# A change to a kernel

A Trainium2 kernel in raw Bass. Each change is traced through the code before it is run; then its result is given, and at the end why.

## The inputs

From the reference program:

~~~python
kernel_name = 'mk_conv_preact_d1_conv_nhwc384_839e98'
_drawn_inputs = setup_inputs
def setup_inputs(seed: int = 0):
    np.random.seed(seed)
    _w = jnp.asarray
    def _rec_inputs():
        import jax
        import jax.numpy as jnp
        _gk = jax.random.key(seed)
        x = -0.000357 + 1 * jax.random.normal(jax.random.fold_in(_gk, 1), (16, 56, 56, 384), jnp.float32)
        return x
    x = _rec_inputs()
    def _L0_conv_setup():
        import jax, jax.numpy as jnp
        import numpy as np
        WS = 7
        HEADS = 12
        HEAD_DIM = 32
        EMBED = 384
        SHIFTED = True
        DISP = WS // 2
        N = WS * WS
        NEG = float('-inf')
        def _shift_masks():
            ul = np.zeros((N, N), np.float32)
            ul[-DISP * WS:, :-DISP * WS] = NEG
            ul[:-DISP * WS, -DISP * WS:] = NEG
            lr = np.zeros((WS, WS, WS, WS), np.float32)
            lr[:, -DISP:, :, :-DISP] = NEG
            lr[:, :-DISP, :, -DISP:] = NEG
            lr = lr.reshape(N, N)
            return (ul, lr)
        def _rel_indices():
            idx = np.array([[x, y] for x in range(WS) for y in range(WS)])
            rel = idx[None, :, :] - idx[:, None, :] + WS - 1
            return rel
        key = jax.random.key(seed)
        k1, k2, k3, k4, k5 = jax.random.split(key, 5)
        B, H, W = (16, 56, 56)
        x = jax.random.normal(k1, (B, H, W, EMBED), jnp.float32)
        w_qkv = jax.random.normal(k2, (3 * HEADS * HEAD_DIM, EMBED), jnp.float32) * 0.02
        pos_emb = jax.random.normal(k3, (2 * WS - 1, 2 * WS - 1), jnp.float32)
        w_out = jax.random.normal(k4, (EMBED, HEADS * HEAD_DIM), jnp.float32) * 0.02
        b_out = jax.random.normal(k5, (EMBED,), jnp.float32) * 0.02
        return {'x': x, 'w_qkv': w_qkv, 'pos_emb': pos_emb, 'w_out': w_out, 'b_out': b_out}
    _L0_conv_all = _L0_conv_setup()
    _L0_conv_in = {k: v for k, v in _L0_conv_all.items() if k in ('w_qkv', 'pos_emb', 'w_out', 'b_out', )}
    del _L0_conv_all
    return {
        "x": x,
        "L0_conv_w_qkv": _L0_conv_in["w_qkv"],
        "L0_conv_pos_emb": _L0_conv_in["pos_emb"],
        "L0_conv_w_out": _L0_conv_in["w_out"],
        "L0_conv_b_out": _L0_conv_in["b_out"],
    }
def setup_inputs(seed=0):
    import zlib
    import numpy as np
    out = dict(_drawn_inputs(seed))
    spreads = {}
    factors = {'L0_conv_b_out': 2.851}
    for name, (base, spread) in spreads.items():
        noise = np.random.default_rng([zlib.crc32(name.encode()), seed]).standard_normal(out[name].shape)
        drawn = base * np.exp(spread * noise) if base else spread * noise
        out[name] = jnp.asarray(drawn.astype(out[name].dtype))
    for name, factor in factors.items():
        out[name] = (out[name] * factor).astype(out[name].dtype)
    return out
~~~

## The kernel

This version passes the check below. Parts that the changes do not touch are left out, as marked.

~~~python
from contextlib import ExitStack
import numpy as np
import concourse.bass as bass
from concourse import mybir
B, H, W, C = 16, 56, 56, 384
WS, HEADS, HD = 7, 12, 32
DISP = WS // 2
N = WS * WS
NW = W // WS
ROWS = B * (H // WS)
PAIRS = NW // 2
PT = 2 * N
RT = NW * N
PAD = 64
KC = C // 128
GROUPS = 32
GC = C // GROUPS
EPS = 1e-5
HH = HEADS // 2
TALL = WS - DISP
BIG = 1e30
SP_, SLABS, ST = 112, 4, 7
HALVES = 2 * SLABS
IMG_ROWS = H // WS
LAST = ROWS // 2 - 1
CONSTS = [("ident", 128), ("perm_in", 2 * PT), ("perm_out", 256), ("flip", 128), ("mask_rows", 512),
# ... lines 27 to 32 left out
CONST_COLS = _at
BIAS_K = 64 + N + 5
def place(kind, r, wc):
    if kind == 0:
        return r * 2 * WS + wc
    return wc * TALL + r if r < TALL else 2 * WS * TALL + wc * DISP + (r - TALL)
def constants():
    t = {n: np.zeros((128, k), np.float32) for n, k in CONSTS}
# ... lines 41 to 43 left out
    for kind in range(2):
# ... lines 45 to 62 left out
    t["pick"][m0 + 3], t["pick"][m0 + 4] = BIG * low, BIG * ~low
    t["pick_scale"][:m0, 0] = 1
    t["pick_scale"][m0:, 1] = 1
    rows = t["mask_rows"].reshape(128, 4, 2, PAD)
    mask = t["mask"].reshape(2, PAD, 4, N)
    for bottom in range(2):
        for edge in range(2):
            kind = 2 * bottom + edge
            rows[m0, kind, :, N:] = -1
            if edge:
                rows[m0 + 1, kind, 1, :N] = -1.0 * ~right
                rows[m0 + 2, kind, 1, :N] = -1.0 * right
                mask[1, :N, kind] -= BIG * (right[:, None] != right[None, :])
            if bottom:
                rows[m0 + 3, kind, :, :N] = -1.0 * ~low
                rows[m0 + 4, kind, :, :N] = -1.0 * low
                mask[:, :N, kind] -= BIG * (low[:, None] != low[None, :])
    half = np.arange(128) // PAD
    t["same_window"][:] = -1.0 * (half[:, None] == half[None, :])
    ch = np.arange(C).reshape(KC, 128).T
    t["group"][:] = (ch[:, :, None] // GC == np.arange(GROUPS)).reshape(128, -1)
    t["mean_of"][:] = 1.0 / (SP_ * HALVES)
    t["ones"][:] = 1.0
    return np.concatenate([t[n] for n, _ in CONSTS], axis=1)
def need(eng, sem, value):
    if isinstance(value, int) and value <= 0:
        return
    eng.wait_ge(sem, value)
FILL = [([("q", 0), ("k", 0)], [("q", 1)]),
        ([("k", 1), ("q", 2)], [("k", 2)]),
        ([("v", 0)], [("x", 0), ("v", 1)]),
        ([("x", 1), ("v", 2), ("x", 2)], [("v", 3)])]
ROW_UNITS = [u for a, b in FILL for u in a + b]
STAT = {5: ("mean", 0), 6: ("var", 0)}
STAT_KINDS = ("mean", "var")
FZ, FZ_VAR = 22, 7
BS_MADE, SC_MADE = 13, 18
BN_AT = [7, 7, 6, 6, 6, 0, 0, 0]
def step_units(k):
    first, second = FILL[k % 4]
    return first + ([STAT[k]] if k in STAT else []), second
UNITS = sum(len(a) + len(b) for a, b in map(step_units, range(8)))
PRO_UNITS = 12 + 2 + 2 + 3 + 13
def unit_at(k, kind, i):
    n = sum(len(a) + len(b) for a, b in map(step_units, range(k)))
    a, b = step_units(k)
    return n + (a + b).index((kind, i))
ROW_FIRST = PRO_UNITS - 13
def v_unit(n, odd, p):
    if isinstance(n, int) and n == 0 and odd == 0:
        return ROW_FIRST + ROW_UNITS.index(("v", p))
    k = (0 if odd else 4) + (2 if p < 2 else 3)
    return PRO_UNITS + UNITS * (n if odd else n - 1) + unit_at(k, "v", p)
def build(nc, x, w_qkv, pos, w_out, b_out, const, y):
    fp32, f16, bf16, i32 = mybir.dt.float32, mybir.dt.float16, mybir.dt.bfloat16, mybir.dt.int32
    ALU, ACT, AX = mybir.AluOpType, mybir.ActivationFunctionType, mybir.AxisListType
    RMAX = bass.bass_isa.ReduceOp.max
    xt = x.rearrange("b h (e s) c -> b (h e) s c", s=SLABS * ST)
    ctx = ExitStack()
    with ctx:
        def sb(name, shape, dt):
            return ctx.enter_context(nc.sbuf_tensor(name, shape, dt))
        def sem(name):
            return ctx.enter_context(nc.semaphore(name))
        cst = sb("cst", [128, CONST_COLS], fp32)
        def const_of(name, rows=128):
            a, b = CONST_AT[name]
            return cst[0:rows, a:b]
        ident = const_of("ident")
        perm_in = const_of("perm_in", PT).rearrange("p (k n) -> p k n", k=2)
        perm_out = const_of("perm_out").rearrange("p (k n) -> p k n", k=2)
        mask_c = const_of("mask").rearrange("p (k n) -> p k n", k=4)
        group = const_of("group").rearrange("p (c g) -> p c g", c=KC)
        wnat = sb("wnat", [128, 9, C], fp32)
        wonat = sb("wonat", [128, 3, C], fp32)
# ... lines 138 to 196 left out
        ps_sa = ctx.enter_context(nc.psum_tensor("ps_sa", [128, 2, 512], fp32))
        ps_st = ctx.enter_context(nc.psum_tensor("ps_st", [128, 2, 512], fp32))
        ps_pv = ctx.enter_context(nc.psum_tensor("ps_pv", [128, 512], fp32))
        ps_post = ctx.enter_context(nc.psum_tensor("ps_post", [128, 512], fp32))
        ps_pj = [ctx.enter_context(nc.psum_tensor(f"ps_pj{i}", [128, 512], fp32)) for i in range(2)]
# ... lines 202 to 240 left out
        STACK = 24 * 16
        LOADS = (2 * 3 + 4) * 16
        STORES = [32, 32, 32, 64]
        def unit_count(n, k, kind, i):
            return PRO_UNITS + UNITS * n + unit_at(k, kind, i) + 1
        def hi_index(n, k, kind, i):
            before = 10 + 20 * n + 10 * (k // 4)
            return before + [u for u in ROW_UNITS if u[0] != "x"].index((kind, i))
        def x_units(n, k, c):
            return 6 + 6 * n + 3 * (k // 4) + c
        def x_free(n, odd):
            if isinstance(n, int) and n == 0 and not odd:
                return ROW_FIRST + ROW_UNITS.index(("v", PAIRS - 1)) + 1
            return unit_count(n if odd else n - 1, 3 if odd else 7, "v", PAIRS - 1)
        def move_row(eng, dram_, tile_of, sems, pair, load, at):
            na, nb = TALL, DISP
# ... lines 257 to 276 left out
        def rows_of(n, odd):
            first = 2 * WS * (n & 3) + WS * odd
            after = 2 * WS * ((n + 1) & 3) if odd else first + WS
            return (n >> 2) & (B - 1), first + DISP, after
        def bias_kind(n, odd, pair):
            edge = 1 if pair == PAIRS - 1 else 0
            if not odd:
                return edge
            return (((n & 3) + 1) >> 2) * 2 + edge
        block = ctx.enter_context(nc.Block())
        @block.sync
        def _(sp):
# ... lines 289 to 292 left out
            def slab(img, s):
                sp.dma_start(sx[:, :, :], xt[img, :, s * ST:(s + 1) * ST, :]).then_inc(s_slab, 16)
# ... lines 295 to 302 left out
            def load_row(n, odd):
                at = rows_of(n, odd)
                for p in range(PAIRS):
                    move_row(sp, x, xs[:, odd, p, :], s_load[odd], p, True, at)
            load_row(0, 0)
            load_row(0, 1)
            for s in range(1, SLABS):
                sp.wait_ge(s_bn, s)
                slab(0, s)
            sp.wait_ge(s_bn, SLABS)
            slab(1, 0)
            sp.wait_ge(s_bn, SLABS + 1)
            slab(1, 1)
            def reach(sem, value):
                if not (isinstance(value, int) and value <= 0):
                    sp.wait_ge(sem, value)
                    sp.sem_inc(s_reached, 1)
            def stack_row(b, done_units, free):
                reach(s_pjr, done_units)
                reach(s_st, free)
                for part, (qp, kp) in enumerate(((qkh, qkh), (qkl, qkh), (qkh, qkl))):
                    for g in range(4):
                        rows = slice(32 * g, 32 * g + 32)
                        to = slice(32 * part, 32 * part + 32)
                        sp.dma_start(qst[to, b, g, :, :], qp[rows, 0:KC, :]).then_inc(s_stack[b], 16)
                        sp.dma_start(kst[to, b, g, :, :], kp[rows, KC:2 * KC, :]).then_inc(s_stack[b], 16)
            stack_row(0, ROW_FIRST + 6, 0)
            def step(n, first=False, last=False):
                for k in range(8):
                    odd, p, t = k // 4, k % 4, 8 * n + k
                    if p == 1 and not last:
                        reach(s_xb, 8 * n + 4 * odd + 4)
                        reach(s_pj, ROW_FIRST + 13 if first and odd else
                             (ROW_FIRST if first else unit_count(n - 1, 4 * odd + 3, "x", 2)))
                        load_row(n + 1, odd)
                    if p == 2 and not (last and odd):
                        stack_row(1 - odd, unit_count(n, 4 * odd + 1, "k", 2), 8 * n + 4 * odd)
                    if k == 5 and not last:
                        m = n + 2
                        reach(s_bn, SLABS + 2 + n)
                        slab_at = (m & 3) * ST
                        img = ((m >> 2) + 1) & (B - 1)
                        sp.dma_start(sx[:, :, :], xt[img, :, bass.ds(slab_at, ST), :]).then_inc(s_slab, 16)
                    if not (first and k < 3):
                        store(t - 3, n, k - 3)
            def store(t, n, j):
                reach(s_fin, t + 1)
                if j < 0:
                    n, j = n - 1, j + 8
                at = rows_of(n, j // 4)
                move_row(sp, y, xb[:, j, :], s_store[j], j % 4, False, at)
            step(0, first=True)
            with nc.sync.Fori(1, LAST) as n:
                step(n)
            step(LAST, last=True)
            for j in range(5, 8):
                store(8 * LAST + j, LAST, j)
            for j in range(8):
                sp.wait_ge(s_store[j], STORES[j % 4] * (LAST + 1))
        @block.gpsimd
        def _(pool):
            nc.gpsimd.memset(bn[:, :], 0.0).then_inc(s_init, 1)
# ... lines 365 to 373 left out
            nc.gpsimd.partition_all_reduce(gmax[:, :], amax[:, :], 128, RMAX).then_inc(s_gmax, 1)
            def x_low(unit, index, slot, b, c, used):
                pool.wait_ge(s_pjr, unit)
                pool.wait_ge(s_xh, index + 1)
                need(pool, s_pj, used)
                nc.gpsimd.tensor_tensor(xl[:, b, c, :, 0:N], xn[:, slot, :, :], xh[:, b, c, :, 0:N],
                                        ALU.subtract).then_inc(s_xl, 1)
            def residual(t, n, j, first=False):
                if j >= 8:
                    n, j = n + 1, j - 8
                pool.wait_ge(s_load[j // 4], LOADS * (n + 1))
                need(pool, s_store[j], STORES[j % 4] * n)
                nc.gpsimd.tensor_tensor(xb[:, j, :], xs[:, j // 4, j % 4, :], bout[:, :], ALU.add).then_inc(s_xb, 1)
            for c in range(KC):
                x_low(ROW_FIRST - KC + c + 1, c, c % 2, 0, c, 0)
            for c in range(KC):
                x_low(ROW_FIRST + ROW_UNITS.index(("x", c)) + 1, KC + c, (KC + c) % 2, 1, c, 0)
            pool.wait_ge(s_pjr, 14)
            for j in range(3):
                residual(j, 0, j)
            def split_probabilities(t, x_lows):
                pool.wait_ge(s_dm, t + 2 if not isinstance(t, int) else min(t + 2, 8 * (LAST + 1)))
                pool.wait_ge(s_xl, x_lows)
                pool.wait_ge(s_ph, t + 1)
                need(pool, s_pv, t)
                nc.gpsimd.tensor_tensor(pl[PAD:, :, PAD:PAD + N], pf[PAD:, :, :], ph[PAD:, :, PAD:PAD + N],
                                        ALU.subtract).then_inc(s_pl[1], 1)
            def step(n, first=False, last=False):
                for k in range(8):
                    t = 8 * n + k
                    if not (first and k < 2):
                        x_before = [0, 0, 0, 1, 3, 3, 3, 4][k]
                        split_probabilities(t - 2, 6 + 6 * n + (min(x_before, 3) if last else x_before))
                        pool.wait_ge(s_pl[1], t - 1)
                    if not (last and k + 3 >= 8):
                        residual(t + 3, n, k + 3, first)
                    pool.wait_ge(s_ml, t + 1)
                    need(pool, s_st, t - 1)
                    nc.gpsimd.tensor_tensor(
                        dm[:, k % 2, :, :],
                        const_of("eye").unsqueeze(1).broadcast_to([128, 2 * HEADS, N]),
                        m2[:, k % 2, :, :].rearrange("p a h -> p (a h)").unsqueeze(2).broadcast_to([128, 2 * HEADS, N]),
                        ALU.mult).then_inc(s_dm, 1)
                    for kind, c in step_units(k)[0] + step_units(k)[1]:
                        if kind == "x" and not (last and k >= 4):
                            x_low(unit_count(n, k, "x", c), x_units(n, k, c), (k // 4 + c) % 2, k // 4, c,
                                  x_free(n, k // 4))
            step(0, first=True)
            with nc.gpsimd.Fori(1, LAST) as n:
                step(n)
            step(LAST, last=True)
            split_probabilities(8 * (LAST + 1) - 2, 6 * LAST + 9)
            split_probabilities(8 * (LAST + 1) - 1, 6 * LAST + 9)
        @block.scalar
        def _(act):
            def high(unit, kind, i, b, p_free, stack_sem, stack_need, bank):
                act.wait_ge(s_pj, unit)
                if kind == "v":
                    need(act, s_pv, p_free)
                    nc.scalar.activation(vh[:, b, i, :, 0:HD], ps_pj[bank][:, 0:C].rearrange("p (h d) -> p h d", h=HEADS),
                                         ACT.Copy).then_inc(s_hi, 1)
                else:
                    need(act, stack_sem, stack_need)
                    nc.scalar.activation(qkh[:, (KC if kind == "k" else 0) + i, :], ps_pj[bank][:, 0:RT],
                                         ACT.Copy).then_inc(s_hi, 1)
            def x_high(unit, slot, b, c, used):
                act.wait_ge(s_pjr, unit)
                need(act, s_pj, used)
                nc.scalar.activation(xh[:, b, c, :, 0:N], xn[:, slot, :, :], ACT.Copy).then_inc(s_xh, 1)
            act.wait_ge(s_init, 8)
            for c in range(KC):
                x_high(ROW_FIRST - KC + c + 1, c % 2, 0, c, 0)
            u = ROW_FIRST
            for kind, i in ROW_UNITS:
                if kind == "x":
                    x_high(u + 1, (KC + i) % 2, 1, i, 0)
                else:
                    high(u + 1, kind, i, 0, 0, None, 0, u % 2)
                u += 1
            def units(n, k, part, first, last):
                base = PRO_UNITS + UNITS * n
                odd = k // 4
                for kind, i in step_units(k)[part]:
                    j = unit_at(k, kind, i)
                    if kind in STAT_KINDS:
                        continue
                    if kind == "x":
                        x_high(base + j + 1, (odd + i) % 2, odd, i, x_free(n, odd))
                    else:
                        high(base + j + 1, kind, i, 1 - odd, 8 * n + 4 * odd - 4 + i + 1,
                             s_stack[odd], STACK * (n + 1), j % 2)
            def step(n, first=False, last=False):
                for k in range(8):
                    t = 8 * n + k
                    if not (first and k < 3):
                        attended_high(t - 3)
                    if not (last and k >= 4):
                        units(n, k, 0, first, last)
                    if not (first and k < 1):
                        probabilities(t - 1)
                    if not (last and k >= 4):
                        units(n, k, 1, first, last)
            def attended_high(t):
                act.wait_ge(s_at, t + 1)
                need(act, s_out, t)
                nc.scalar.activation(ath[:, :, :], at_out[:, :, 0:PT], ACT.Copy).then_inc(s_ah, 1)
            def probabilities(t):
                act.wait_ge(s_st, t + 1)
                for w in range(2):
                    need(act, s_pl[w], t)
                nc.scalar.activation(pf[:, :, :].rearrange("p (a h) n -> p a (h n)", a=2), ps_st[:, :, 0:HH * N], ACT.Exp,
                                     scale=sc[:, 0:1])
                need(act, s_pv, t)
                for w in range(2):
                    rows = slice(w * PAD, (w + 1) * PAD)
                    e = nc.scalar.activation(
                        ph[rows, :, w * PAD:w * PAD + N].rearrange("p (a h) n -> p a h n", a=2),
                        ps_st[rows, :, 0:HH * N].rearrange("p a (h n) -> p a h n", h=HH), ACT.Exp, scale=sc[rows, 0:1])
                e.then_inc(s_ph, 1)
            act.wait_ge(s_pre, SC_MADE)
            step(0, first=True)
            with nc.scalar.Fori(1, LAST) as n:
                step(n)
            step(LAST, last=True)
            end = 8 * (LAST + 1)
            attended_high(end - 3)
            probabilities(end - 1)
            attended_high(end - 2)
            attended_high(end - 1)
        @block.vector
        def _(dve):
            made = [0]
            def pre(ins):
                made[0] += 1
                ins.then_inc(s_pre, 1)
                dve.wait_ge(s_pre, made[0])
# ... lines 510 to 515 left out
            dve.wait_ge(s_gmax, 1)
            pre(nc.vector.tensor_scalar(gmax[:, 0:2], gmax[:, 0:2], 2.0 ** -20, None, ALU.max))
            pre(nc.vector.tensor_scalar(p2[:, 0:2].bitcast(i32), gmax[:, 0:2].bitcast(i32), 0x7F800000, None, ALU.bitwise_and))
            pre(nc.vector.reciprocal(sg[:, 0:2], p2[:, 0:2]))
            pre(nc.vector.scalar_tensor_tensor(sc[:, 0:1], p2[:, 0:1], HD ** -0.5, p2[:, 0:1], ALU.mult, ALU.mult))
            pre(nc.vector.scalar_tensor_tensor(sc[:, 1:2], sg[:, 0:1], HD ** 0.5, sg[:, 0:1], ALU.mult, ALU.mult))
            pre(nc.vector.tensor_tensor(sc[:, 2:3], p2[:, 0:1], p2[:, 1:2], ALU.mult))
            pre(nc.vector.tensor_scalar(gmax[:, 2:3], gmax[:, 2:3], sc[:, 1:2], 2.0 ** -60, ALU.mult, ALU.max))
            pre(nc.vector.tensor_scalar(p2[:, 2:3].bitcast(i32), gmax[:, 2:3].bitcast(i32), 0x7F800000, None, ALU.bitwise_and))
            pre(nc.vector.reciprocal(sg[:, 2:3], p2[:, 2:3]))
            pre(nc.vector.tensor_scalar(bs[:, :], bn[:, :], sc[:, 1:2], None, ALU.mult))
            assert made[0] == BS_MADE
            pre(nc.vector.tensor_scalar(bd[:, :], bs[:, :], sg[:, 2:3], None, ALU.mult))
            pre(nc.vector.tensor_copy(bhi[:, :], bd[:, :]))
            pre(nc.vector.tensor_tensor(blo[:, :], bd[:, :], bhi[:, :], ALU.subtract))
            pre(nc.vector.tensor_copy(bt[:, :, :].rearrange("p a b -> p (a b)"), const_of("mask_rows")))
            for w in range(2):
                cols = slice(w * PAD, w * PAD + N)
                for part, at in ((bhi, 0), (blo, 64)):
                    nc.vector.tensor_copy(bt[at:at + N, :, cols],
                                          part[at:at + N, :].unsqueeze(1).broadcast_to([N, 4, N])).then_inc(s_bias, 1)
            ps_ = const_of("pick_scale")
            pre(nc.vector.scalar_tensor_tensor(rscale[:, :], ps_[:, 0:1], p2[:, 2:3], ps_[:, 1:2], ALU.mult, ALU.add))
            nc.vector.tensor_scalar(rb[:, :, :], const_of("pick").unsqueeze(1).broadcast_to([128, HH, N]),
                                    rscale[:, 0:1], None, ALU.mult).then_inc(s_bias, 1)
            nc.vector.tensor_copy(blk[:, :], const_of("same_window")).then_inc(s_bias, 1)
            assert made[0] == SC_MADE
            u = 0
            for kind in ("w", "o"):
                for c in range(KC):
                    for a in range(3 if kind == "w" else 1):
# ... lines 547 to 549 left out
                        dve.wait_ge(s_pj, u + 1)
                        nc.vector.tensor_scalar(hi_[:, c, cols], ps_pj[u % 2][:, 0:C], s, None, ALU.mult).then_inc(s_cast, 1)
                        dve.wait_ge(s_cast, u + 1)
                        nc.vector.scalar_tensor_tensor(lo_[:, c, cols], ps_pj[u % 2][:, 0:C], s, hi_[:, c, cols],
# ... lines 554 to 562 left out
            def measure(slab_slot, groups, done):
                for g in groups:
                    last = nc.vector.bn_stats(st6[:, slab_slot, g, :], sx[:, :, g * GC:(g + 1) * GC])
                if done:
                    last.then_inc(s_bn, 1)
            def stat_sums():
                nc.vector.tensor_reduce(red1[:, :], st6[:, :, :, 1:5:3].rearrange("p s g e -> p g s e"), AX.XY,
                                        ALU.add).then_inc(s_fz, 1)
                nc.vector.tensor_reduce(red2[:, :], st6[:, :, :, 2:6:3].rearrange("p s g e -> p g s e"), AX.XY,
                                        ALU.add).then_inc(s_fz, 1)
# ... lines 573 to 587 left out
            def stat_var(unit, bank):
                dve.wait_ge(s_pj, unit)
                nc.vector.tensor_scalar(varb[:, :], ps_pj[bank][:, 0:GROUPS], EPS, None, ALU.add).then_inc(s_pjr, 1)
                dve.wait_ge(s_pjr, unit)
                nc.vector.tensor_copy(rs2[:, :], varb[:, :]).then_inc(s_fz, 1)
            def stat_coef(slot, base, i):
                v, y = varb[:, :], rs0[:, :]
                if i == 0:
                    ins = nc.vector.tensor_scalar(rs1[:, :].bitcast(i32), v.bitcast(i32), 1, None, ALU.logical_shift_right)
                elif i == 1:
                    ins = nc.vector.tensor_scalar(y.bitcast(i32), rs1[:, :].bitcast(i32), -1.0, float(0x5F3759DF),
# ... lines 599 to 615 left out
                ins.then_inc(s_fz, 1)
            def stat_step(slot, base, i):
                dve.wait_ge(s_fz, base + FZ_VAR + i)
                stat_coef(slot, base, i)
# ... lines 620 to 626 left out
            for i in range(15):
                stat_step(0, 0, i)
            u += 2
            dve.wait_ge(s_slab, 16 * (SLABS + 1))
            measure(0, range(GROUPS), True)
            dve.wait_ge(s_fz, FZ)
            def x_norm(unit, bank, index, slot, img, c):
                dve.wait_ge(s_pj, unit)
                need(dve, s_xh, index - 1)
                need(dve, s_xl, index - 1)
                nc.vector.tensor_scalar(xn[:, slot, :, :].rearrange("p w n -> p (w n)"), ps_pj[bank][:, 0:RT],
                                        coef[:, img, c:c + 1], coef[:, img, KC + c:KC + c + 1],
                                        ALU.subtract, ALU.mult).then_inc(s_pjr, 1)
            def low(bank, hi, kind, i, b, p_free, stack_sem, stack_need):
                dve.wait_ge(s_hi, hi)
                if kind == "v":
                    need(dve, s_pv, p_free)
                    nc.vector.tensor_tensor(vl[:, b, i, :, :], ps_pj[bank][:, 0:C].rearrange("p (h d) -> p h d", h=HEADS),
                                            vh[:, b, i, :, 0:HD], ALU.subtract).then_inc(s_pjr, 1)
                else:
                    need(dve, stack_sem, stack_need)
                    a = (KC if kind == "k" else 0) + i
                    nc.vector.tensor_tensor(qkl[:, a, :], ps_pj[bank][:, 0:RT], qkh[:, a, :], ALU.subtract).then_inc(s_pjr, 1)
# ... lines 650 to 652 left out
            h = 0
            for kind, i in ROW_UNITS:
                if kind == "x":
                    x_norm(u + 1, u % 2, KC + i, (KC + i) % 2, 0, i)
                else:
                    low(u % 2, h + 1, kind, i, 0, 0, None, 0)
                    h += 1
                u += 1
            assert u == PRO_UNITS
            def units(n, k, part, first):
                base, odd = PRO_UNITS + UNITS * n, k // 4
                for kind, i in step_units(k)[part]:
                    j = unit_at(k, kind, i)
                    if kind == "x":
                        if i == 0:
                            dve.wait_ge(s_fz, FZ * (n + 1))
                        x_norm(base + j + 1, j % 2, x_units(n, k, i), (odd + i) % 2, (n + 1) >> 2, i)
                    elif kind == "mean":
                        stat_mean(base + j + 1, j % 2, FZ * (n + 1))
                    elif kind == "var":
                        stat_var(base + j + 1, j % 2)
                    else:
                        low(j % 2, hi_index(n, k, kind, i) + 1, kind, i, 1 - odd,
                            8 * n + 4 * odd - 4 + i + 1, s_stack[odd], STACK * (n + 1))
            def logits(t, n, k):
                dve.wait_ge(s_sa, t + 1)
                bias = bc[:, bias_kind(n, k // 4, k % 4), :]
                nc.vector.tensor_tensor(lg[:, :, :, :], ps_sa[:, :, 0:HH * N].rearrange("p a (h n) -> p a h n", h=HH),
                                        bias.unsqueeze(1).unsqueeze(1).broadcast_to([128, 2, HH, N]),
                                        ALU.add).then_inc(s_lg, 1)
            def attended_low(t):
                dve.wait_ge(s_ah, t + 1)
                need(dve, s_out, t)
                nc.vector.tensor_tensor(atl[:, :, :], at_out[:, :, 0:PT], ath[:, :, :], ALU.subtract).then_inc(s_al, 1)
            def maxima(t, k):
                dve.wait_ge(s_lg, t + 1)
                nc.vector.tensor_reduce(mx[:, k % 2, :], lg[:, :, :, :].rearrange("p a h n -> p (a h) n"), AX.X,
                                        ALU.max).then_inc(s_mx, 1)
            def maxima_high(t, k):
                dve.wait_ge(s_mx, t + 1)
                need(dve, s_dm, t - 1)
                nc.vector.tensor_copy(m2[:, k % 2, 0, :], mx[:, k % 2, :]).then_inc(s_mh, 1)
            def maxima_low(t, k):
                dve.wait_ge(s_mh, t + 1)
                nc.vector.tensor_tensor(m2[:, k % 2, 1, :], mx[:, k % 2, :], m2[:, k % 2, 0, :], ALU.subtract).then_inc(s_ml, 1)
            def invert(t):
                dve.wait_ge(s_pv, t + 1)
                nc.vector.reciprocal(rv[:, :], pv_out[:, :, HD]).then_inc(s_rv, 1)
            def normalize(t):
                dve.wait_ge(s_rv, t + 1)
                need(dve, s_at, t)
                nc.vector.tensor_tensor(av[:, :, :], pv_out[:, :, 0:HD], rv[:, :].unsqueeze(2).broadcast_to([128, HEADS, HD]),
                                        ALU.mult).then_inc(s_av, 1)
            def output(t, j):
                dve.wait_ge(s_out, t + 1)
                dve.wait_ge(s_xb, t + 1)
                nc.vector.scalar_tensor_tensor(xb[:, j % 8, :], ps_post[0:PT, 0:C], sc[0:PT, 2:3], xb[:, j % 8, :],
                                               ALU.mult, ALU.add).then_inc(s_fin, 1)
            def split_probabilities(t):
                dve.wait_ge(s_ph, t + 1)
                need(dve, s_pv, t)
                nc.vector.tensor_tensor(pl[0:PAD, :, 0:N], pf[0:PAD, :, :], ph[0:PAD, :, 0:N],
                                        ALU.subtract).then_inc(s_pl[0], 1)
            def step(n, first=False, last=False):
                measured = 0
                for k in range(8):
                    t = 8 * n + k
                    def between(i):
                        i += 10 * (k - 6) - 5
                        if not last and 0 <= i < 15:
                            stat_step(((n + 1) >> 2) + 1, FZ * (n + 1), i)
                    logits(t, n, k)
                    between(0)
                    if not (first and k < 3):
                        attended_low(t - 3)
                    between(1)
                    maxima(t, k)
                    between(2)
                    if not last and k == 0:
                        dve.wait_ge(s_slab, 16 * (SLABS + 2 + n))
                    if not last and BN_AT[k]:
                        measure((n + 1) & 3, range(measured, measured + BN_AT[k]), measured + BN_AT[k] == GROUPS)
                        measured += BN_AT[k]
                    if not last and k == 5:
                        dve.wait_ge(s_bn, SLABS + 2 + n)
                        stat_sums()
                    maxima_high(t, k)
                    between(3)
                    if not (last and k >= 4):
                        units(n, k, 0, first)
                    between(4)
                    maxima_low(t, k)
                    if not (first and k < 2):
                        invert(t - 2)
                    between(5)
                    if not (first and k < 2):
                        normalize(t - 2)
                    between(6)
                    if not (first and k < 3):
                        output(t - 3, k - 3)
                    between(7)
                    if not (first and k < 1):
                        split_probabilities(t - 1)
                    between(8)
                    if not (last and k >= 4):
                        units(n, k, 1, first)
                    between(9)
            step(0, first=True)
            with nc.vector.Fori(1, LAST) as n:
                step(n)
            step(LAST, last=True)
            end = 8 * (LAST + 1)
            attended_low(end - 3)
            invert(end - 2)
            normalize(end - 2)
            output(end - 3, 5)
            split_probabilities(end - 1)
            attended_low(end - 2)
            invert(end - 1)
            normalize(end - 1)
            output(end - 2, 6)
            attended_low(end - 1)
            output(end - 1, 7)
        @block.tensor
        def _(pe):
            mm = nc.tensor.matmul
            def bank_free(unit):
                need(pe, s_pjr, unit - 2)
            pe.wait_ge(s_const, 16 * (4 + 2 * N))
            u = 0
            for kind in ("w", "o"):
                for c in range(KC):
                    for a in range(3 if kind == "w" else 1):
                        bank_free(u + 1)
                        for i in range(3):
# ... lines 788 to 798 left out
            def stat_unit(kind, unit, bank, fz):
                bank_free(unit)
                pe.wait_ge(s_fz, fz)
                mm(ps_pj[bank][:, 0:GROUPS], const_of("mean_of", SP_), (red1 if kind == "mean" else red4)[:, :],
                   start=True, stop=True).then_inc(s_pj, 1)
# ... lines 804 to 806 left out
            def x_unit(unit, bank, b, c, loaded):
                bank_free(unit)
                pe.wait_ge(s_load[b], loaded)
                for p in range(PAIRS):
                    m = nc.tensor.transpose(ps_pj[bank][:, p * PT:(p + 1) * PT], xs[:, b, p, c * 128:(c + 1) * 128],
                                            perm_in[:, 1 if p == PAIRS - 1 else 0, :])
                m.then_inc(s_pj, 1)
# ... lines 814 to 828 left out
            for c in range(KC):
                x_unit(u + 1, u % 2, 0, c, LOADS)
                u += 1
            for kind, i in ROW_UNITS:
                if kind == "x":
                    x_unit(u + 1, u % 2, 1, i, LOADS)
                else:
                    project_unit(u + 1, u % 2, kind, i, 0, KC)
                u += 1
            def units(n, k, part, last):
                base, odd = PRO_UNITS + UNITS * n, k // 4
                for kind, i in step_units(k)[part]:
                    j = unit_at(k, kind, i)
                    if kind == "x":
                        x_unit(base + j + 1, j % 2, odd, i, LOADS * (n + (1 if last else 2)))
                    elif kind in STAT_KINDS:
                        stat_unit(kind, base + j + 1, j % 2, FZ * (n + 1) + (2 if kind == "mean" else 6))
                    else:
                        project_unit(base + j + 1, j % 2, kind, i, 1 - odd, 6 * n + 6 + 3 * odd)
            def score_blocks(out, b, p, hh, transposed, **flags):
                for hi in range(HH):
                    c, g = divmod(hh * HH + hi, 4)
                    for w in range(2):
                        cols = slice((2 * p + w) * N, (2 * p + w + 1) * N)
                        q_, k_ = qst[0:96, b, g, c, cols], kst[0:96, b, g, c, cols]
                        a, r = (k_, q_) if transposed else (q_, k_)
                        m = mm(out[w * PAD:w * PAD + N, hh, hi * N:(hi + 1) * N], a, r, **flags)
                return m
            def scores(t, n, k):
                odd, p = k // 4, k % 4
                if p == 0:
                    pe.wait_ge(s_stack[odd], STACK * (n + 1))
                need(pe, s_lg, t)
                for hh in range(2):
                    m = score_blocks(ps_sa, odd, p, hh, False, start=True, stop=True)
                m.then_inc(s_sa, 1)
            def transposed_scores(t, n, k):
                odd, p = k // 4, k % 4
                pe.wait_ge(s_dm, t + 1)
                need(pe, s_ph, t)
                kind = bias_kind(n, odd, p)
                for hh in range(2):
                    out = ps_st[:, hh, 0:HH * N]
                    mm(out, bt[0:BIAS_K, kind, :], rb[0:BIAS_K, :, :].rearrange("p h n -> p (h n)"),
                       start=True, stop=False, skip_group_check=True)
                    for part in range(2):
                        h0 = part * HEADS + hh * HH
                        mm(out, blk[:, :], dm[:, k % 2, h0:h0 + HH, :].rearrange("p h n -> p (h n)"),
                           start=False, stop=False, skip_group_check=True)
                    m = score_blocks(ps_st, odd, p, hh, True, start=False, stop=True, skip_group_check=True)
                m.then_inc(s_st, 1)
            def attend(t, n, k):
                odd, p = k // 4, k % 4
                for w in range(2):
                    pe.wait_ge(s_pl[w], t + 1)
                pe.wait_ge(s_pjr, v_unit(n, odd, p) + 1)
                need(pe, s_av, t)
                for h in range(HEADS):
                    mm(pv_out[:, h, :], ph[:, h, :], vh[:, odd, p, h, :], start=True, stop=False, skip_group_check=True)
                    mm(pv_out[:, h, 0:HD], ph[:, h, :], vl[:, odd, p, h, :], start=False, stop=False, skip_group_check=True)
                    m = mm(pv_out[:, h, :], pl[:, h, :], vh[:, odd, p, h, :], start=False, stop=True, skip_group_check=True)
                m.then_inc(s_pv, 1)
            def transpose_attended(t, k):
                pe.wait_ge(s_av, t + 1)
                need(pe, s_fin, t)
                for c in range(KC):
                    m = nc.tensor.transpose(at_out[:, c, :],
                                            av[:, 4 * c:4 * c + 4, :].rearrange("p h d -> p (h d)"),
                                            perm_out[:, 1 if k % 4 == PAIRS - 1 else 0, :])
                m.then_inc(s_at, 1)
            def project_out(t):
                pe.wait_ge(s_al, t + 1)
                for c in range(KC):
                    for n_, (a, w) in enumerate(((ath, woh), (ath, wol), (atl, woh))):
                        m = mm(ps_post[0:PT, 0:C], a[:, c, :], w[:, c, :], start=c == 0 and n_ == 0,
                               stop=c == KC - 1 and n_ == 2)
                m.then_inc(s_out, 1)
            def back(n, k, lag):
                return (n, k - lag) if k >= lag else (n - 1, k - lag + 8)
            def step(n, first=False, last=False):
                for k in range(8):
                    t = 8 * n + k
                    scores(t, n, k)
                    if not (first and k < 3):
                        transpose_attended(t - 3, k - 3 + 8)
                    if not (last and k >= 4):
                        units(n, k, 0, last)
                    if not (first and k < 2):
                        attend(t - 2, *back(n, k, 2))
                    if not (first and k < 1):
                        transposed_scores(t - 1, *back(n, k, 1))
                    if not (first and k < 3):
                        project_out(t - 3)
                    if not (last and k >= 4):
                        units(n, k, 1, last)
            pe.wait_ge(s_init, 8)
            pe.wait_ge(s_zero, 1)
            pe.wait_ge(s_bias, 6)
            step(0, first=True)
            with nc.tensor.Fori(1, LAST) as n:
                step(n)
            step(LAST, last=True)
            end = 8 * (LAST + 1)
            transpose_attended(end - 3, 5)
            attend(end - 2, LAST, 6)
            transposed_scores(end - 1, LAST, 7)
            project_out(end - 3)
            transpose_attended(end - 2, 6)
            attend(end - 1, LAST, 7)
            project_out(end - 2)
            transpose_attended(end - 1, 7)
            project_out(end - 1)
def kernel(x, L0_conv_w_qkv, L0_conv_pos_emb, L0_conv_w_out, L0_conv_b_out):
    import concourse.bacc as bacc
    from concourse.bass_utils import run_bass_kernel_spmd
    arrays = {"x": x, "w_qkv": L0_conv_w_qkv, "pos": L0_conv_pos_emb, "w_out": L0_conv_w_out,
              "b_out": L0_conv_b_out, "tables": constants()}
    arrays = {f"in_{k}": np.ascontiguousarray(v) for k, v in arrays.items()}
    nc = bacc.Bacc("TRN2", target_bir_lowering=False, num_devices=1)
    args = [nc.dram_tensor(k, a.shape, mybir.dt.from_np(a.dtype), kind="ExternalInput").ap() for k, a in arrays.items()]
    out = nc.dram_tensor("out", (B, H, W, C), mybir.dt.float32, kind="ExternalOutput").ap()
    build(nc, *args, out)
    r = run_bass_kernel_spmd(nc, [arrays], core_ids=[0])
    return r.results[0]["out"]
~~~

## The check

Each version is built for the chip and then run in the instruction-level simulator with its race detector on. The run must end, and the outputs must be finite and agree with the reference within bounds. A version can fail by a data race, a semaphore race, a deadlock, NaN or inf, wrong values, a read of memory that it has not written, or a refusal by the build. The simulator fills memory that was never written with NaN and refuses most reads of bytes that still belong to an earlier tile.

## Change 1, to the kernel above

~~~diff
--- before.py
+++ after.py
@@ -88,25 +88,26 @@
     if isinstance(value, int) and value <= 0:
         return
     eng.wait_ge(sem, value)
-FILL = [([("q", 0), ("k", 0)], [("q", 1)]),
-        ([("k", 1), ("q", 2)], [("k", 2)]),
-        ([("v", 0)], [("x", 0), ("v", 1)]),
-        ([("x", 1), ("v", 2), ("x", 2)], [("v", 3)])]
-ROW_UNITS = [u for a, b in FILL for u in a + b]
+FILL = [([("q", 0)], [("k", 0)], [("q", 1)]),
+        ([("k", 1)], [("q", 2)], [("k", 2)]),
+        ([("v", 0)], [("x", 0), ("x", 1)], [("v", 1)]),
+        ([("x", 2)], [("v", 2)], [("v", 3)])]
+ROW_UNITS = [u for parts in FILL for part in parts for u in part]
 STAT = {5: ("mean", 0), 6: ("var", 0)}
 STAT_KINDS = ("mean", "var")
 FZ, FZ_VAR = 22, 7
 BS_MADE, SC_MADE = 13, 18
 BN_AT = [7, 7, 6, 6, 6, 0, 0, 0]
 def step_units(k):
-    first, second = FILL[k % 4]
-    return first + ([STAT[k]] if k in STAT else []), second
-UNITS = sum(len(a) + len(b) for a, b in map(step_units, range(8)))
+    first, second, third = FILL[k % 4]
+    return first, second + ([STAT[k]] if k in STAT else []), third
+def all_units(ks):
+    return [u for k in ks for part in step_units(k) for u in part]
+UNITS = len(all_units(range(8)))
 PRO_UNITS = 12 + 2 + 2 + 3 + 13
 def unit_at(k, kind, i):
-    n = sum(len(a) + len(b) for a, b in map(step_units, range(k)))
-    a, b = step_units(k)
-    return n + (a + b).index((kind, i))
+    return len(all_units(range(k))) + all_units([k]).index((kind, i))
+X_TICK = [next(k for k in range(4) if ("x", c) in all_units([k])) for c in range(KC)]
 ROW_FIRST = PRO_UNITS - 13
 def v_unit(n, odd, p):
     if isinstance(n, int) and n == 0 and odd == 0:
@@ -333,7 +334,7 @@
                     if p == 1 and not last:
                         reach(s_xb, 8 * n + 4 * odd + 4)
                         reach(s_pj, ROW_FIRST + 13 if first and odd else
-                             (ROW_FIRST if first else unit_count(n - 1, 4 * odd + 3, "x", 2)))
+                             (ROW_FIRST if first else unit_count(n - 1, 4 * odd + X_TICK[2], "x", 2)))
                         load_row(n + 1, odd)
                     if p == 2 and not (last and odd):
                         stack_row(1 - odd, unit_count(n, 4 * odd + 1, "k", 2), 8 * n + 4 * odd)
@@ -402,8 +403,8 @@
                 for k in range(8):
                     t = 8 * n + k
                     if not (first and k < 2):
-                        x_before = [0, 0, 0, 1, 3, 3, 3, 4][k]
-                        split_probabilities(t - 2, 6 + 6 * n + (min(x_before, 3) if last else x_before))
+                        x_before = sum(u[0] == "x" for u in all_units(range(min(k, 4) if last else k)))
+                        split_probabilities(t - 2, 6 + 6 * n + x_before)
                         pool.wait_ge(s_pl[1], t - 1)
                     if not (last and k + 3 >= 8):
                         residual(t + 3, n, k + 3, first)
@@ -414,7 +415,7 @@
                         const_of("eye").unsqueeze(1).broadcast_to([128, 2 * HEADS, N]),
                         m2[:, k % 2, :, :].rearrange("p a h -> p (a h)").unsqueeze(2).broadcast_to([128, 2 * HEADS, N]),
                         ALU.mult).then_inc(s_dm, 1)
-                    for kind, c in step_units(k)[0] + step_units(k)[1]:
+                    for kind, c in all_units([k]):
                         if kind == "x" and not (last and k >= 4):
                             x_low(unit_count(n, k, "x", c), x_units(n, k, c), (k // 4 + c) % 2, k // 4, c,
                                   x_free(n, k // 4))
@@ -450,10 +451,10 @@
                 else:
                     high(u + 1, kind, i, 0, 0, None, 0, u % 2)
                 u += 1
-            def units(n, k, part, first, last):
+            def units(n, k, parts):
                 base = PRO_UNITS + UNITS * n
                 odd = k // 4
-                for kind, i in step_units(k)[part]:
+                for kind, i in sorted([u for part in parts for u in step_units(k)[part]], key=lambda u: u[0] == "x"):
                     j = unit_at(k, kind, i)
                     if kind in STAT_KINDS:
                         continue
@@ -468,11 +469,11 @@
                     if not (first and k < 3):
                         attended_high(t - 3)
                     if not (last and k >= 4):
-                        units(n, k, 0, first, last)
+                        units(n, k, (0, 1))
                     if not (first and k < 1):
                         probabilities(t - 1)
                     if not (last and k >= 4):
-                        units(n, k, 1, first, last)
+                        units(n, k, (2,))
             def attended_high(t):
                 act.wait_ge(s_at, t + 1)
                 need(act, s_out, t)
@@ -715,19 +716,23 @@
                                         ALU.subtract).then_inc(s_pl[0], 1)
             def step(n, first=False, last=False):
                 measured = 0
+                steps = iter(range(15) if not last else ())
+                def between():
+                    i = next(steps, None) if k >= 6 else None
+                    if i is not None:
+                        stat_step(((n + 1) >> 2) + 1, FZ * (n + 1), i)
                 for k in range(8):
                     t = 8 * n + k
-                    def between(i):
-                        i += 10 * (k - 6) - 5
-                        if not last and 0 <= i < 15:
-                            stat_step(((n + 1) >> 2) + 1, FZ * (n + 1), i)
+                    if k == 7:
+                        between()
                     logits(t, n, k)
-                    between(0)
+                    if k == 7:
+                        between()
                     if not (first and k < 3):
                         attended_low(t - 3)
-                    between(1)
+                    if k == 7:
+                        between()
                     maxima(t, k)
-                    between(2)
                     if not last and k == 0:
                         dve.wait_ge(s_slab, 16 * (SLABS + 2 + n))
                     if not last and BN_AT[k]:
@@ -736,27 +741,36 @@
                     if not last and k == 5:
                         dve.wait_ge(s_bn, SLABS + 2 + n)
                         stat_sums()
+                    if k == 7:
+                        between()
                     maxima_high(t, k)
-                    between(3)
+                    if k == 7:
+                        between()
                     if not (last and k >= 4):
                         units(n, k, 0, first)
-                    between(4)
+                    if k == 7:
+                        between()
                     maxima_low(t, k)
                     if not (first and k < 2):
                         invert(t - 2)
-                    between(5)
+                    if k == 7:
+                        between()
                     if not (first and k < 2):
                         normalize(t - 2)
-                    between(6)
+                    if k == 7:
+                        between()
+                    if not (last and k >= 4):
+                        units(n, k, 1, first)
+                    between()
                     if not (first and k < 3):
                         output(t - 3, k - 3)
-                    between(7)
+                    between()
                     if not (first and k < 1):
                         split_probabilities(t - 1)
-                    between(8)
+                    between()
                     if not (last and k >= 4):
-                        units(n, k, 1, first)
-                    between(9)
+                        units(n, k, 2, first)
+                    between()
             step(0, first=True)
             with nc.vector.Fori(1, LAST) as n:
                 step(n)
@@ -915,12 +929,14 @@
                         units(n, k, 0, last)
                     if not (first and k < 2):
                         attend(t - 2, *back(n, k, 2))
+                    if not (last and k >= 4):
+                        units(n, k, 1, last)
                     if not (first and k < 1):
                         transposed_scores(t - 1, *back(n, k, 1))
                     if not (first and k < 3):
                         project_out(t - 3)
                     if not (last and k >= 4):
-                        units(n, k, 1, last)
+                        units(n, k, 2, last)
             pe.wait_ge(s_init, 8)
             pe.wait_ge(s_zero, 1)
             pe.wait_ge(s_bias, 6)
~~~

### Trace

1. The diff, hunk by hunk.
 - `FILL`, `ROW_UNITS`, `step_units`, `all_units`, `UNITS`, `unit_at`, `X_TICK`: each tick now has three parts. The units share the `ps_pj` banks and count on `s_pj` and `s_pjr`.
 - Sync `step`: the `s_pj` threshold before `load_row`, which overwrites `xs`.
 - Pool `step`: `x_before` on `s_xl`, and iteration over `all_units([k])`.
 - ACT `units` and `step`: parts (0, 1) sorted with x last, then part 2. Touches `vh`, `qkh`, `xh`, `s_hi`, `s_xh`.
 - DVE `step`: `between` draws from an iterator; part 1 sits after `normalize`, part 2 last. Touches `s_fz`, `s_pjr`, `coef`, `xn`.
 - PE `step`: part 1 between `attend` and `transposed_scores`, part 2 last.

2. Unit order. Old flat row: q0 k0 q1 k1 q2 k2 v0 x0 v1 x1 v2 x2 v3. New: q0 k0 q1 k1 q2 k2 v0 x0 x1 v1 x2 v2 v3. Both have 13, so `assert u == PRO_UNITS` holds with 12+2+2+3+13 = 32, and `ROW_FIRST` is 19. `UNITS` = 26 + 2 = 28. It is even, so `j % 2` keeps alternating with the global unit number across iterations. PE and DVE both walk parts 0, 1, 2, hence the same order as `unit_at`. Tick 5: k1 | q2, mean | k2. Tick 6: v0 | x0, x1, var | v1.

3. Helper positions that remain as literals. `v_unit` uses tick 2 for p < 2 and tick 3 otherwise: v0, v1 are in `FILL[2]`, v2, v3 in `FILL[3]`. `x_free` uses tick 3 or 7 for v3, still the last unit of the row. `stack_row` waits for k2 at tick 4·odd+1, still the last q/k unit. `X_TICK` = [2, 2, 3], so the sync wait asks for x2 at tick 4·odd+3, where it now is; all three transposes of the old `xs` row are counted before the reload. `hi_index` filters x out: q0 k0 q1 k1 q2 k2 v0 v1 v2 v3, unchanged.

4. The `xn` slots: can x1, now straight after x0, overwrite data still being read? Slot is `(odd + i) % 2`, index 6+6n+3·odd+i, so slot = index mod 2. `x_norm` waits `s_xh` and `s_xl` at index−1, meaning index−2 has been consumed. n=1: x0 is 12 (slot 0), x1 is 13 (slot 1), x2 is 14 (slot 0, after 12). Odd half: 15 needs 13, 16 needs 14, 17 needs 15. Prologue indices 3, 4, 5 need counts 2, 3, 4. The reuse distance is two everywhere, and those two waits order it.

5. PSUM banks. `bank_free(unit)` needs `s_pjr` ≥ unit−2; for projections DVE's `low` increments it after waiting `s_hi`, so the ACT read is over too. At tick 2, x1 reuses v0's bank after v0's `low`; v1 reuses x0's after its `x_norm`. At tick 6, var reuses x0's bank and v1 reuses x1's. A PE write and a reader on one bank therefore stay separated by semaphore, as the Trainium skill's PSUM page demands.

6. The sorted ACT order: at tick 3, v2 comes before x2, though the unit order is x2, v2. Could this block? ACT `high` for v2 waits `s_pj` for v2. PE issues x2, `attend(t-2)`, then v2, whose bank wait is for v1, not x2. So v2 reaches `s_pj` without ACT's x2. DVE does x2 in part 0 without needing ACT's x2 copy (it needs x0's), then `low` for v2 in part 1. ACT then does x2 on `s_pjr`, already independent of ACT. `s_hi` stays v0, v1, v2, v3 and `s_xh` stays x0, x1, x2. No cycle comes from the swap.

7. Tick 2 across engines, t = 8n+2. ACT must finish x0 and x1 before `probabilities(t-1)`. Those need DVE part 1, which follows `normalize(t-2)`, which needs `attend(t-2)`. PE's `attend(t-2)` precedes PE part 1 and needs, beside the `s_pjr` count of its v unit:
 - `s_pl[0]` ≥ t−1 from DVE tick k−1;
 - `s_pl[1]` ≥ t−1 from pool at this tick, after `s_ph` ≥ t−1, which is `probabilities(t-2)` from ACT's previous tick;
 - `s_av` ≥ t−2, from DVE's previous tick.
 `normalize(t-2)` needs `s_at` ≥ t−2, from `transpose_attended(t-3)` early in this PE tick. PE part 1 precedes `transposed_scores(t-1)`, and that needs `s_dm` ≥ t (pool's previous tick) and `s_ph` ≥ t−1. ACT then gets `s_st` ≥ t. DVE `output(t-3)` waits for `project_out`, which follows without needing DVE part 2. DVE's `split_probabilities(t-1)` waits for ACT after its parts 0 and 1, both served. The chain always descends.

8. Pool. x lows of earlier ticks give `x_before` = 0, 0, 0, 2, 3, 3, 3, 5. Pool issues a tick's lows after that tick's split, so at tick 3 it has issued 6+6n+2, exactly the value waited for. On the last trip `min(k, 4)` yields 3 from tick 4 on, agreeing with the closing `6 * LAST + 9`. DVE's x2 at tick 3 needs x0's low, from pool tick 2, which waits for `s_ml` of tick 2 and for nothing of a later tick. No pool wait reaches forward.

9. Loads for the earlier x1. `x_unit` waits `s_load[b]` ≥ LOADS·(n+2), the same threshold x0 already used at tick 2. Sync issues that row at tick 1 after `s_xb` ≥ 8n+4, from pool tick 0 (`residual` of 8n+3). For `xh`, `x_free` wants v3 of tick 7 of n−1 (even) or tick 3 of n (odd); both precede tick 2 or 6. In trip 0 it is 19+12+1 = 32, the end of the prologue. Projections read buffer 1−odd, with counts 6n+6 and 6n+9: x2 at tick 3 is in time for tick 4. The inside of `project_unit` is left out.

10. Statistics: do fifteen steps still run, after var? `stat_step` 0 waits for base+7, whose last increment comes from `stat_var` at tick 6 part 1. The first live `between()` stands just after that part. Tick 6 has four calls: after part 1, `output`, split, part 2. Tick 7 has twelve. That makes 16 for 15 steps; the last lands after tick 7's split. 7+15 = 22 = `FZ`, so `s_fz` reaches 22(n+2) by the end of the trip, which x0 of the next trip requires. Earlier `between` calls at ticks below 6 yield None without consuming the iterator. The closure reads `k` after the loop has bound it, and `last` gives an empty iterator. `stat_mean` and `stat_coef` are partly left out.

11. `coef` hazard: at tick 7, x2 reads slot (n+1)>>2 while the steps write ((n+1)>>2)+1. Slots differ, and the next reader waits on `s_fz`. The mean unit needs base+2 from `stat_sums`, issued in tick 5 before any units; PE meets it without DVE part 1.

12. `vh` reuse: v2 at tick 3 of n needs `s_pv` ≥ 8n−1, which is `attend(8n-2)`, run at tick 0. k0, now after `attend`, needs `s_stack[odd]` ≥ STACK·(n+1); for odd = 1 that stack was issued at tick 2, whose thresholds are k2 of tick 1 and `s_st` 8n. Earlier events both.

13. Weighing. Counts, slots, banks and wait chains close. The riskiest new access is `x_norm` of x1 into `xn` directly behind x0, closed by `need(dve, s_xl, index - 1)` and its `s_xh` twin; next is ACT's v2-before-x2 order, closed by `bank_free` lagging two units. The forecast is a pass, with some doubt left to the unprinted bodies.

Verdict before the run: it passes the check (chance of passing: 92 in 100).

### Result

The version passed the check.

## Why change 1 passed

A near version deadlocked:

~~~text
DeadlockException: Deadlock detected!
simulate(): machine quiescent with 6 timeline(s) still parked — deadlock:
  Core 0: DVE waits for an instruction of its own.
  The program has branches, so an instruction said to be still to come may never run.
  Core 0: DVE is stuck at I-2397 (TensorScalarPtr, kernel.py:597): statistics_step (Sem109) is 28 and must be >= 29. DVE I-2397 (TensorScalarPtr, kernel.py:597) would add 1, but DVE is stuck at it; 37 more instructions would add to it.
[cut]
~~~

From that version to this one:

~~~diff
--- before.py
+++ after.py
@@ -717,17 +717,21 @@
             def step(n, first=False, last=False):
                 measured = 0
+                steps = iter(range(15) if not last else ())
+                def between():
+                    i = next(steps, None) if k >= 6 else None
+                    if i is not None:
+                        stat_step(((n + 1) >> 2) + 1, FZ * (n + 1), i)
                 for k in range(8):
                     t = 8 * n + k
-                    def between(i):
-                        i += 10 * (k - 6) - 5
-                        if not last and 0 <= i < 15:
-                            stat_step(((n + 1) >> 2) + 1, FZ * (n + 1), i)
+                    if k == 7:
+                        between()
                     logits(t, n, k)
-                    between(0)
+                    if k == 7:
+                        between()
                     if not (first and k < 3):
                         attended_low(t - 3)
-                    between(1)
+                    if k == 7:
+                        between()
                     maxima(t, k)
-                    between(2)
                     if not last and k == 0:
                         dve.wait_ge(s_slab, 16 * (SLABS + 2 + n))
@@ -738,27 +742,34 @@
                         dve.wait_ge(s_bn, SLABS + 2 + n)
                         stat_sums()
+                    if k == 7:
+                        between()
                     maxima_high(t, k)
-                    between(3)
+                    if k == 7:
+                        between()
                     if not (last and k >= 4):
                         units(n, k, 0, first)
-                    between(4)
+                    if k == 7:
+                        between()
                     maxima_low(t, k)
                     if not (first and k < 2):
                         invert(t - 2)
-                    between(5)
+                    if k == 7:
+                        between()
                     if not (first and k < 2):
                         normalize(t - 2)
-                    between(6)
+                    if k == 7:
+                        between()
                     if not (last and k >= 4):
                         units(n, k, 1, first)
+                    between()
                     if not (first and k < 3):
                         output(t - 3, k - 3)
-                    between(7)
+                    between()
                     if not (first and k < 1):
                         split_probabilities(t - 1)
-                    between(8)
+                    between()
                     if not (last and k >= 4):
                         units(n, k, 2, first)
-                    between(9)
+                    between()
             step(0, first=True)
             with nc.vector.Fori(1, LAST) as n:
~~~

The easiest place to break was the run of fifteen coefficient steps on DVE. `stat_step` opens with `dve.wait_ge(s_fz, base + FZ_VAR + i)`. The seventh count it needs comes from `nc.vector.tensor_copy(rs2[:, :], varb[:, :]).then_inc(s_fz, 1)` in `stat_var`, on the same engine. The change moves var of tick 6 into part 1, which DVE runs after `normalize`.

In the near version, `i += 10 * (k - 6) - 5` makes `between(5)` at tick 6 the first live step, one place before `normalize` and ahead of `units(n, k, 1, first)`. In trip 0 the base is 22, so step 0 wants 29 while six increments give 28. The message prints exactly those values and says that DVE is stuck on its own instruction. `statistics_step` is likely `s_fz`. The Trainium skill's PSUM page calls the VectorE queue strict FIFO, so `stat_var` behind the wait cannot run.

Here the first live call at tick 6 is the `between()` directly after part 1. Four calls at tick 6 and twelve at tick 7 make 16 places for 15 steps, so `s_fz` still reaches 44 by the end of trip 0. In the kernel before the change, var sat in the first part, ahead of that wait. The deciding rule comes from the code and the message.

On a chip. No chip run of this version is shown, and a pass in the simulator leaves that open.

The trace in hindsight. The forecast was right. Step 10 decided it: it found that the first live call stands just after part 1 and that 7 + 15 = 22, the very point where the near version stuck. The recounts agree: 28 units, `x_before` 0, 0, 0, 2, 3, 3, 3, 5, and four plus twelve calls. Step 13 ranked `x_norm` and the ACT order as riskiest, while the near run shows the place of var before step 0 to be a tighter spot. Steps 9, 10 and 11 lean on the left-out bodies of `project_unit`, `stat_mean` and `stat_coef`. The pass settles those doubts for the simulator.

To carry over. When a unit is moved later in one engine's program, check each wait on that same engine that counts the unit's increment: the first such wait must stand after the unit's new place, and the places that remain must still hold all the steps.
